# Rebalancing the last stage: inverse RMS groups, lag of the gating step, and residual adds split between Pool and Vector

A Trainium2 kernel in raw Bass, reviewed for correctness before it was run.

## The reference

~~~python
import numpy as np
import jax
import jax.numpy as jnp
def _softmax(x, axis=-1):
    return jax.nn.softmax(x, axis=axis)
def _gelu(x):
    return jax.nn.gelu(x, approximate=True)
def _silu(x):
    return jax.nn.silu(x)
def _sigmoid(x):
    return jax.nn.sigmoid(x)
def _layernorm(x, axis=-1, eps=1e-05):
    m = jnp.mean(x, axis=axis, keepdims=True)
    v = jnp.var(x, axis=axis, keepdims=True)
    return (x - m) / jnp.sqrt(v + eps)
def _scatter_add(tgt, idx, src, axis=0):
    return tgt.at[idx].add(src)
def _segment_sum(src, seg, n):
    return jax.ops.segment_sum(src, seg, n)
kernel_name = 'mk_recurrent_d1_jaxref_r4_dee1c3'
def setup_inputs(seed: int=0):
    np.random.seed(seed)
    _w = jnp.asarray
    def _L0_attn_setup():
        import jax, jax.numpy as jnp
        import numpy as np
        B, S, H = (4, 512, 512)
        key = jax.random.key(seed)
        k1, k2, k3 = jax.random.split(key, 3)
        xav_qkv = float(np.sqrt(6.0 / (H + 3 * H)))
        xav_out = float(np.sqrt(6.0 / (H + H)))
        return {'hidden_states': jax.random.normal(k1, (B, S, H), dtype=jnp.float32), 'w_qkv': jax.random.uniform(k2, (3 * H, H), minval=-xav_qkv, maxval=xav_qkv, dtype=jnp.float32), 'b_qkv': jnp.zeros((3 * H,), dtype=jnp.float32), 'w_out': jax.random.uniform(k3, (H, H), minval=-xav_out, maxval=xav_out, dtype=jnp.float32), 'b_out': jnp.zeros((H,), dtype=jnp.float32)}
    _L0_attn_in = _L0_attn_setup()
    def _L0_ffn_setup():
        import jax, jax.numpy as jnp
        import numpy as np
        TOP_K = 2
        EPS = 1e-06
        key = jax.random.key(seed)
        ks = jax.random.split(key, 5)
        B, S, D, E = (4, 512, 512, 8)
        sd = 1.0 / np.sqrt(D)
        return {'x': jax.random.normal(ks[0], (B, S, D), jnp.float32), 'router_w': jax.random.normal(ks[1], (D, E), jnp.float32) * sd, 'router_b': jnp.zeros((E,), jnp.float32), 'expert_w': jax.random.normal(ks[2], (E, D, D), jnp.float32) * sd, 'expert_b': jnp.zeros((E, D), jnp.float32), 'proj_w': jax.random.normal(ks[3], (D, D), jnp.float32) * sd, 'proj_b': jnp.zeros((D,), jnp.float32), 'norm_w': jnp.ones((D,), jnp.float32)}
    _L0_ffn_in = _L0_ffn_setup()
    _d = {'L0_attn_hidden_states': _L0_attn_in['hidden_states'], 'L0_attn_w_qkv': _L0_attn_in['w_qkv'], 'L0_attn_b_qkv': _L0_attn_in['b_qkv'], 'L0_attn_w_out': _L0_attn_in['w_out'], 'L0_attn_b_out': _L0_attn_in['b_out'], 'L0_ffn_router_w': _L0_ffn_in['router_w'], 'L0_ffn_router_b': _L0_ffn_in['router_b'], 'L0_ffn_expert_w': _L0_ffn_in['expert_w'], 'L0_ffn_expert_b': _L0_ffn_in['expert_b'], 'L0_ffn_proj_w': _L0_ffn_in['proj_w'], 'L0_ffn_proj_b': _L0_ffn_in['proj_b'], 'L0_ffn_norm_w': _L0_ffn_in['norm_w']}
    _x0 = _d['L0_attn_hidden_states']
    _d['L0_attn_hidden_states'] = jax.random.normal(jax.random.fold_in(jax.random.key(seed), 1), (2, 1024, 512), dtype=_x0.dtype)
    del _x0
    return _d
def reference(L0_attn_hidden_states, L0_attn_w_qkv, L0_attn_b_qkv, L0_attn_w_out, L0_attn_b_out, L0_ffn_router_w, L0_ffn_router_b, L0_ffn_expert_w, L0_ffn_expert_b, L0_ffn_proj_w, L0_ffn_proj_b, L0_ffn_norm_w):
    def _L0_attn_ref(hidden_states, w_qkv, b_qkv, w_out, b_out):
        import jax, jax.numpy as jnp
        import numpy as np
        B, S, H = (4, 512, 512)
        Bc, Sc, Hc = hidden_states.shape
        scaling = jnp.sqrt(jnp.asarray(Hc, hidden_states.dtype))
        qkv = jnp.einsum('bsh,oh->bso', hidden_states, w_qkv) + b_qkv
        q, k, v = jnp.split(qkv, 3, axis=-1)
        scores = jnp.einsum('bqh,bkh->bqk', q, k) / scaling
        probs = jax.nn.softmax(scores, axis=-1)
        context = jnp.einsum('bqk,bkh->bqh', probs, v)
        out = jnp.einsum('bsh,oh->bso', context, w_out) + b_out
        return out
    def _L0_ffn_ref(x, router_w, router_b, expert_w, expert_b, proj_w, proj_b, norm_w):
        import jax, jax.numpy as jnp
        import numpy as np
        TOP_K = 2
        EPS = 1e-06
        B, S, D = x.shape
        E = router_b.shape[0]
        logits = jnp.einsum('bsd,de->bse', x, router_w) + router_b
        topk_vals, topk_idx = jax.lax.top_k(logits, TOP_K)
        topk_w = jax.nn.softmax(topk_vals, axis=-1)
        full_w = jnp.sum(jax.nn.one_hot(topk_idx, E, dtype=x.dtype) * topk_w[..., None], axis=-2)
        xf = x.reshape(-1, D)
        h = jnp.einsum('td,edf->etf', xf, expert_w) + expert_b[:, None, :]
        expert_out = jax.nn.silu(h)
        combined = jnp.einsum('etf,te->tf', expert_out, full_w.reshape(-1, E)).reshape(B, S, D)
        out = jnp.einsum('bsd,df->bsf', combined, proj_w) + proj_b
        y = x + out
        rms = jnp.sqrt(jnp.mean(y * y, axis=-1, keepdims=True) + EPS)
        return norm_w * (y / rms)
    x = L0_attn_hidden_states
    xn = _layernorm(x, axis=-1)
    s = _L0_attn_ref(xn, L0_attn_w_qkv, L0_attn_b_qkv, L0_attn_w_out, L0_attn_b_out)
    g = _silu(_L0_ffn_ref(xn, L0_ffn_router_w, L0_ffn_router_b, L0_ffn_expert_w, L0_ffn_expert_b, L0_ffn_proj_w, L0_ffn_proj_b, L0_ffn_norm_w))
    x = x + s * g
    return x
_drawn_inputs = setup_inputs
def setup_inputs(seed=0):
    import zlib
    import numpy as np
    out = dict(_drawn_inputs(seed))
    spreads = {'L0_attn_b_qkv': (0.0, 0.1),
     'L0_attn_b_out': (0.0, 0.1),
     'L0_ffn_router_b': (0.0, 0.446),
     'L0_ffn_expert_b': (0.0, 0.8),
     'L0_ffn_proj_b': (0.0, 0.387),
     'L0_ffn_norm_w': (1.0, 0.2)}
    factors = {}
    for name, (base, spread) in spreads.items():
        noise = np.random.default_rng([zlib.crc32(name.encode()), seed]).standard_normal(out[name].shape)
        drawn = base * np.exp(spread * noise) if base else spread * noise
        out[name] = jnp.asarray(drawn.astype(out[name].dtype))
    for name, factor in factors.items():
        out[name] = (out[name] * factor).astype(out[name].dtype)
    return out
~~~

## The kernel before

This version passed the check below.

Parts that the change does not touch are left out, as marked.

~~~python
from contextlib import ExitStack
import concourse.bass as bass
from concourse import mybir
P = 128
F32 = mybir.dt.float32
F32R = mybir.dt.float32r
I32 = mybir.dt.int32
ALU = mybir.AluOpType
ACT = mybir.ActivationFunctionType
AX = mybir.AxisListType
ds = bass.ds
LN_EPS = 1e-5
RMS_EPS = 1e-6
RSQRT_SEED = float(0x5F3759DF)
class Chain:
    def __init__(self, eng, sem):
        self.eng, self.sem, self.base, self.k, self.total = eng, sem, 0, 0, 0
    def __call__(self, ins):
        self.k += 1
        ins.then_inc(self.sem, 1)
        self.eng.wait_ge(self.sem, self.base + self.k)
    def enter(self, turn, steps):
        self.total = self.base + self.k
        self.base, self.k, self.steps = self.total + turn * steps, 0, steps
    def leave(self, turns):
        assert self.k == self.steps, (self.k, self.steps)
        self.base, self.k = self.total + turns * self.steps, 0
def gated_attention_moe(nc, x, w_qkv, b_qkv, w_out_t, b_out, router_w, router_b,
                        expert_w, expert_b, proj_w, proj_b, norm_w, out):
    B, S, D = x.shape
    E = router_w.shape[1]
    T = B * S
    KC = D // P
    G = T // P
    GB = S // P
    QB = 4
    NB = GB // QB
    NP = E + 2
    SLOT_TILES = 2 * T // P + E
    R, RY = 4, 8
    SPLITS = (0, 1, 2, E - 1, 3, 4, 5, 6, E)
    EARLY = 4
    SCALE = float(D) ** -0.5
    assert D == KC * P == 512 and GB % QB == 0 and SLOT_TILES % 2 == 0
    x_v = x.rearrange("b (t p) h -> b p t h", p=P)
    x_g = x.rearrange("b (t p) h -> (b t) p h", p=P)
# ... lines 47 to 51 left out
    xn_d = nc.dram_tensor("xn_scratch", (T, D), F32).ap()
    s_d = nc.dram_tensor("s_scratch", (T, D), F32).ap()
    y_d = nc.dram_tensor("y_scratch", (SLOT_TILES * P, D), F32).ap()
    tab_d = nc.dram_tensor("slot_token", (SLOT_TILES * P, 1), I32).ap()
# ... lines 56 to 58 left out
    with ExitStack() as ctx:
        def sb(name, shape, dt=F32, stack=ctx):
            return stack.enter_context(nc.sbuf_tensor(name, shape, dt))
        def sem(name):
            return ctx.enter_context(nc.semaphore(name))
# ... lines 64 to 78 left out
        shift = sb("shift", [P, G])
        small = sb("small", [P, 12, 16])
        rw = sb("rw", [P, KC, NP])
        rw_hl = sb("rw_hl", [P, KC, 2, NP], F32R)
# ... lines 83 to 121 left out
        xbs = (xb, xb1)
        assert B == 2 and GB == 2 * KC
        with ExitStack() as a:
            W = sb("W", [P, E, 2, KC, D], F32R, a)
# ... lines 126 to 130 left out
        with ExitStack() as a:
            xf = sb("xf", [P, G - R, D], F32, a)
            sf = sb("sf", [P, G - R, D], F32, a)
            yy = sb("yy", [P, G, D], F32, a)
            y1 = sb("y1", [P, RY, D], F32, a)
            y2 = sb("y2", [P, RY, D], F32, a)
# ... lines 137 to 142 left out
            sq = sb("sq", [P, 2, D], F32, a)
        x_at = lambda g: xb[:, g, :] if g < R else xf[:, g - R, :]
        s_at = lambda g: xb[:, R + g, :] if g < R else sf[:, g - R, :]
        rows = (xn[:, 0, :], xn[:, 1, :], xg[:, 0, :], xg[:, 1, :])
        bvb = prob[:, 0:KC * P].rearrange("p (c n) -> p c n", c=KC)
# ... lines 148 to 155 left out
        sc = ctx.enter_context(nc.psum_tensor("sc", [P, 2, 2, 512], F32))
        tp = ctx.enter_context(nc.psum_tensor("tp", [P, 2, KC, P], F32))
        ab = ctx.enter_context(nc.psum_tensor("ab", [P, 2, D], F32))
# ... lines 159 to 205 left out
        e_lo = sem("e_lo")
        w_hi = sem("w_hi")
        w_lo = sem("w_lo")
        be_in = sem("be_in")
        ix_in = sem("ix_in")
        xg_in = sems("xg_in", 4)
        g_t = sem("g_t")
        g_hi = sem("g_hi")
        g_lo = sem("g_lo")
        silu_d = sem("silu_d")
        y_st = sems("y_st", 2)
        fin_x = sems("fin_x", G // R)
        fin_s = sems("fin_s", G // R)
        vec2_in = sem("vec2_in")
        pb_hi = sem("pb_hi")
        pb_lo = sem("pb_lo")
        y_in = sems("y_in", RY)
        y1_done = sem("y1_done")
        c_done = sem("c_done")
        c_t = sem("c_t")
        c_hi = sem("c_hi")
        c_lo = sem("c_lo")
        xn_back = sem("xn_back")
        sq_d = sem("sq_d")
        z_done = sem("z_done")
        r_done = sem("r_done")
        g_done = sem("g_done")
        m_done = sem("m_done")
        o_done = sem("o_done")
        last_out = sem("last_out")
        o_st = sem("o_st")
        cnt_read = sem("cnt_read")
        block = ctx.enter_context(nc.Block())
        BY_POOL = 6
        LATE = 2 * (len(SPLITS) - EARLY)
        AHEAD = 4
        RMS = ((0, 4), (4, 8), (8, 12), (12, 14), (14, 16))
        assert G == 16
        LAG = 8
        PEEL = E
        def raw_in(k):
            return (we_in[k % 2], 16 * (k // 2 + 1)) if k < BY_POOL else (wr_in[k % 2], 16 * ((k - BY_POOL) // 2 + 1))
        def load_raw(eng, k):
            e = SPLITS[k]
            eng.dma_start(wraw[:, k % 2, :, :], expert_v[e] if e < E else proj_v).then_inc(raw_in(k)[0], 16)
        def halves(m):
            k, c = EARLY + m // 2, slice(m % 2 * KC // 2, (m % 2 + 1) * KC // 2)
            e = SPLITS[k]
            high, low = (W[:, e, 0, c, :], W[:, e, 1, c, :]) if e < E else (pw_h[:, c, :], pw_l[:, c, :])
            return k, wraw[:, k % 2, c, :], high, low
        def rsqrt(eng, link, r, v, t):
            link(eng.tensor_scalar(r.bitcast(I32), v.bitcast(I32), -0.5, RSQRT_SEED, ALU.mult, ALU.add))
            for _ in range(3):
                link(eng.tensor_tensor(t, r, r, ALU.mult))
                link(eng.tensor_tensor(t, t, v, ALU.mult))
                link(eng.tensor_scalar(t, t, -0.5, 1.5, ALU.mult, ALU.add))
                link(eng.tensor_tensor(r, r, t, ALU.mult))
        @block.sync
        def _(sp):
            sp.sem_inc(so_st[0], 16)
            sp.sem_inc(so_st[1], 16)
            for c in range(KC):
                sp.dma_start(raw[2][:, c, :], wqkv_v[2][:, c, :]).then_inc(vo_in[c], 16)
                sp.dma_start(raw[3][:, c, :], wout_v[:, c, :]).then_inc(vo_in[c], 16)
            for h in range(2):
                sp.dma_start(xb[:, h * GB // 2:(h + 1) * GB // 2, :], x_v[0][:, h * GB // 2:(h + 1) * GB // 2, :])\
                    .then_inc(x_in[h], 16)
            for n in (0, 1):
                sp.dma_start(raw[n][:, :, :], wqkv_v[n]).then_inc(qk_in[n], 16)
            for b in range(B):
                with sp.Fori(0, GB // 2) as i:
                    for h in range(2):
                        sp.wait_ge(xn_ready, GB * b + 2 * i + h + 1)
                        sp.dma_start(xn_g[ds(GB * b + 2 * i + h, 1), :, :].rearrange("a p n -> p (a n)"),
                                     xn[:, h, :]).then_inc(xn_st[h], 16)
                    if b == 0:
                        sp.wait_ge(pre_done, 1)
                        sp.dma_start(xb1[:, ds(2 * i, 2), :], x_v[1][:, ds(2 * i, 2), :]).then_inc(x1_in, 16)
                def store_out(i, j):
                    sp.wait_ge(ab_read, 2 + 24 * b + 8 + 8 * i + 4 + j + 1)
                    sp.dma_start(s_g[ds(GB * b + QB * i + j, 1), :, :].rearrange("a p n -> p (a n)"),
                                 so[:, j % 2, :]).then_inc(so_st[j % 2], 16)
                with sp.Fori(0, NB if b + 1 < B else NB - 1) as i:
                    for j in range(QB):
                        store_out(i, j)
# ... lines 291 to 299 left out
                sp.dma_start(y_g[ds(i, 1), :, :].rearrange("a p n -> p (a n)"), yt[:, h, :])\
                    .then_inc(y_st[h], 16)
            for i in range(PEEL):
                store_y(i, i % 2)
            x_all, s_all = (v.rearrange("g p n -> p g n") for v in (x_g, s_g))
            sp.wait_ge(w_lo, LATE)
            sp.dma_start(xb[:, 0:R, :], x_all[:, 0:R, :]).then_inc(fin_x[0], 16)
            with sp.Fori(PEEL // 2, SLOT_TILES // 2) as i:
                for h in range(2):
                    store_y(2 * i + h, h)
            sp.wait_ge(ab_full, 24 * B + SLOT_TILES)
            sp.dma_start(pb[:, :], proj_b.rearrange("(a n) -> a n", a=1)).then_inc(vec2_in, 16)
            sp.dma_start(nrm_bc[:, :], norm_w.rearrange("(a n) -> a n", a=1).to_broadcast([P, D]))\
                .then_inc(vec2_in, 16)
            for q in range(2):
                sp.wait_ge(so_st[q], 16 + 8 * G)
            for n in range(G // R):
                if n + 1 < G // R:
                    w, at = slice(R * n + R, R * n + 2 * R), slice(R * n, R * n + R)
                    sp.wait_ge(c_done, R * n + 1)
                    sp.dma_start(xf[:, at, :], x_all[:, w, :]).then_inc(fin_x[n + 1], 16)
                w = slice(R * n, R * n + R)
                sp.wait_ge(c_done, min(R * n + 3, G))
                sp.dma_start(xb[:, R:2 * R, :] if n == 0 else sf[:, R * n - R:R * n, :], s_all[:, w, :])\
                    .then_inc(fin_s[n], 16)
            for g in range(G):
                if g < G - 1:
                    sp.wait_ge(o_done, g + 1)
                else:
                    sp.wait_ge(last_out, 1)
                sp.dma_start(out_g[g], yy[:, g, :]).then_inc(o_st, 16)
            sp.wait_ge(o_st, 16 * G)
            for q in range(2):
                sp.wait_ge(xn_st[q], 8 * G)
                sp.wait_ge(y_st[q], 8 * SLOT_TILES)
        @block.gpsimd
        def _(pool):
            link = Chain(pool, pl)
            pool.memset(ones[:, :], 1.0).then_inc(const, 1)
            link(pool.memset(ident[:, :], 0.0))
            pool.affine_select(out=ident[:, :], in_=ident[:, :], compare_op=ALU.not_equal, fill=1.0,
                               base=0, pattern=[[-1, P]], channel_multiplier=1).then_inc(const, 1)
            pool.wait_ge(const, 1)
            pool.affine_select(out=tri[:, :], in_=ones[:, :], compare_op=ALU.is_gt, fill=0.0,
                               base=0, pattern=[[1, P]], channel_multiplier=-1).then_inc(const, 1)
            pool.iota(rank8[:, :, :], [[0, G], [-1, E]], base=E, channel_multiplier=0,
                      allow_small_or_imprecise_dtypes=True).then_inc(const, 1)
            pool.iota(thr[:, :, :], [[0, E], [P, G]], base=0, channel_multiplier=0,
                      allow_small_or_imprecise_dtypes=True).then_inc(const, 1)
            pool.iota(slot_i[:, :, :], [[1, SLOT_TILES], [0, E]], base=0, channel_multiplier=0,
                      allow_small_or_imprecise_dtypes=True).then_inc(const, 1)
            pool.iota(ids[:, :], [[P, G]], base=0, channel_multiplier=1).then_inc(const, 1)
            link(pool.memset(zeros[:, :], 0))
            pool.dma_start(tab_d.rearrange("(p i) a -> p (i a)", p=P), zeros[:, :]).then_inc(zero_out, 16)
            link(pool.memset(rw[:, :, :], 0.0))
            link(pool.memset(rb_bc[:, :], 0.0))
# ... lines 356 to 379 left out
            def gather(i, q):
                link(pool.tensor_copy(idx[:, q:q + 1], token[:, ds(i, 1)]))
                pool.nop(nofuse=True)
                pool.indirect_dma_start(rows[q], None, xn_d,
                                        bass.IndirectOffsetOnAxis(idx[:, q:q + 1], 0)).then_inc(xg_in[q], 16)
            for q in range(2):
                pool.wait_ge(xn_st[q], 8 * G)
            pool.wait_ge(ix_in, 16)
            gather(0, 0)
            gather(1, 1)
            early_low(3)
            pool.wait_ge(ptr_done, 1 + G)
            gather(2, 2)
            gather(3, 3)
            with pool.Fori(0, SLOT_TILES // 4 - 1) as i:
                link.enter(i, 4)
                for q in range(4):
                    pool.wait_ge(g_t, 4 * i + q + 1)
                    gather(4 * i + q + 4, q)
            link.leave(SLOT_TILES // 4 - 1)
            for q in range(2):
                pool.wait_ge(y_st[q], 8 * SLOT_TILES)
            def gather_y(g, q):
                for n, y in enumerate((y1, y2)):
                    pool.indirect_dma_start(y[:, q, :], None, y_d,
                                            bass.IndirectOffsetOnAxis((pos1, pos2)[n][:, g:g + 1], 0))\
                        .then_inc(y_in[q], 16)
            def inverse_rms(n):
                w = slice(*RMS[n])
                pool.wait_ge(sq_d, w.stop)
                link(pool.tensor_scalar(small[:, 1, w], small[:, 0, w], 1.0 / D, RMS_EPS, ALU.mult, ALU.add))
                rsqrt(pool, link, small[:, 2, w], small[:, 1, w], small[:, 3, w])
                pool.sem_inc(r_done, 1)
            def add_x(g):
                pool.wait_ge(m_done, g + 1)
                pool.tensor_tensor(yy[:, g, :], yy[:, g, :], x_at(g), ALU.add).then_inc(o_done, 1)
            for g in range(G):
                if g >= RY:
                    pool.wait_ge(c_done, g - RY + 1)
                gather_y(g, g % RY)
                if g == RY + R + 1:
                    inverse_rms(0)
            for g in range(G - 1):
                for n in range(1, len(RMS)):
                    if g == RMS[n][0] - 2:
                        inverse_rms(n)
                add_x(g)
        @block.scalar
        def _(act):
            act.sem_inc(exp_done, 2)
            act.dma_start(bcols[:, :, :], b_qkv).then_inc(vec_in, 16)
            act.dma_start(bo_bc, b_out.rearrange("(a n) -> a n", a=1).to_broadcast([P, D])).then_inc(vec_in, 16)
            def fold_high(n):
                act.wait_ge(fold, n + 1)
                dst = (nw_h if n < KC else mw_h)[:, n % KC, :]
                nc.scalar.copy(dst, sc[:, (n % 4) // 2, n % 2, :]).then_inc(fold_h, 1)
            for n in range(KC):
                fold_high(n)
            for b in range(B):
                def hi(g, t, h):
                    act.wait_ge(t_done, g + 1)
                    nc.scalar.copy(st_h[:, h, :, :], tp[:, h, :, :]).then_inc(hi_done, 1)
                    act.wait_ge(hi_done, g + 1)
                    nc.scalar.copy(xt_h[:, :, ds(t * P, P)], st_h[:, h, :, :]).then_inc(xh_done, 1)
                def v_hi(g, t, h):
                    act.wait_ge(ab_full, 24 * b + t + 1)
                    nc.scalar.copy(v_h[:, ds(t, 1), :].rearrange("p a n -> p (a n)"), ab[:, h, :]).then_inc(ab_hi, 1)
                g0 = GB * b
                hi(g0, 0, 0)
                hi(g0 + 1, 1, 1)
                with act.Fori(0, GB // 2 - 1) as i:
                    for h in range(2):
                        v_hi(g0 + 2 * i + h, 2 * i + h, h)
# ... lines 453 to 468 left out
                def attention_block(i, route_here=False, tail=False):
# ... lines 470 to 477 left out
                    for j in range(QB):
# ... lines 479 to 484 left out
                        nc.scalar.activation(prob[:, :], sc[:, j % 2, :, :].rearrange("p a n -> p (a n)"), ACT.Exp,
                                             bias=small[:, 4 + j, 1:2], scale=SCALE,
                                             accum_out=small[:, 4 + j, 2:3]).then_inc(exp_done, 1)
                        if route_here and j == 0:
                            act.wait_ge(gate_d, 1)
                            nc.scalar.activation(small[:, 10, :], small[:, 9, :], ACT.Exp).then_inc(gate_e, 1)
                    pt_split(QB - 1)
                if b + 1 < B:
                    with act.Fori(0, NB) as i:
                        attention_block(i)
                else:
                    attention_block(0, True)
                    for i in range(1, NB):
                        attention_block(i, tail=i == NB - 1)
# ... lines 499 to 522 left out
                if i == 3:
                    load_next(BY_POOL + 2)
                silu(i, i % 2)
            with act.Fori(PEEL // 2, SLOT_TILES // 2 - 1) as i:
                for h in range(2):
                    g_split(2 * i + h + 1, 1 - h)
                    silu(2 * i + h, h)
            g_split(SLOT_TILES - 1, 1)
            silu(SLOT_TILES - 2, 0)
            silu(SLOT_TILES - 1, 1)
            def scale(g):
                q = g % RY
                act.wait_ge(y_in[q], 32 * (g // RY + 1))
                nc.scalar.mul(y1[:, q, :], y1[:, q, :], w1[:, g:g + 1]).then_inc(y1_done, 1)
            def normalise(g):
                act.wait_ge(fin_x[g // R], 16)
                nc.scalar.activation(yy[:, g, :], x_at(g), ACT.Identity, bias=shift[:, g:g + 1],
                                     scale=rstd[:, g:g + 1]).then_inc(xn_back, 1)
            def c_split(g):
                act.wait_ge(c_t, g + 1)
                nc.scalar.copy(st_h[:, g % 2, :, :], tp[:, g % 2, :, :]).then_inc(c_hi, 1)
            def squares(g):
                act.wait_ge(ab_read, 2 + 24 * B + SLOT_TILES + g + 1)
                nc.scalar.activation(sq[:, g % 2, :], yy[:, g, :], ACT.Square,
                                     accum_out=small[:, 0, g:g + 1]).then_inc(sq_d, 1)
            def gate(g):
                act.wait_ge(r_done, 1 + [a <= g < b for a, b in RMS].index(True))
                act.wait_ge(z_done, g + 1)
                nc.scalar.activation(yy[:, g, :], yy[:, g, :], ACT.Silu, scale=small[:, 2, g:g + 1])\
                    .then_inc(g_done, 1)
            act.wait_ge(vec2_in, 32)
            nc.scalar.copy(pb_h[:, :], pb[:, :]).then_inc(pb_hi, 1)
            for step in range(-2, G + LAG):
                for lag, do in ((0, c_split), (-2, scale), (-2, normalise), (LAG - 1, gate), (1, squares)):
                    if 0 <= step - lag < G:
                        do(step - lag)
        @block.vector
        def _(dve):
            link = Chain(dve, dv)
            vec = nc.vector
            dve.sem_inc(ab_read, 2)
            dve.sem_inc(pt_lo, 1)
            dve.wait_ge(vec_in, 32)
            dve.wait_ge(const, 1)
            vec.tensor_tensor(prod, bcols[:, 0, :], bcols[:, 1, :], ALU.mult).then_inc(pre, 1)
            for c in range(KC):
                vec.tensor_scalar(bvb[:, c, :], ones[:, :], bcols[:, 2, c:c + 1], None, ALU.mult).then_inc(pre, 1)
            def row_stats(b):
                for t in range(GB):
                    if t % (GB // 2) == 0:
                        dve.wait_ge(*((x1_in, 8 * GB) if b else (x_in[t // (GB // 2)], 16)))
                    last = vec.bn_stats(stats[:, t, :], xbs[b][:, t, :])
                link(last)
            def batch_stats(b):
# ... lines 577 to 579 left out
                m, r = mean[:, g0:g0 + GB], rstd[:, g0:g0 + GB]
                a, v = small[:, 0, 0:GB], small[:, 1, 0:GB]
                link(vec.tensor_tensor(a, me, mo, ALU.subtract))
                link(vec.tensor_tensor(a, a, a, ALU.mult))
                link(vec.tensor_tensor(v, ve, vo, ALU.add))
                link(vec.tensor_scalar(a, a, 0.25, LN_EPS, ALU.mult, ALU.add))
                link(vec.scalar_tensor_tensor(v, v, 1.0 / D, a, ALU.mult, ALU.add))
                link(vec.tensor_tensor(m, me, mo, ALU.add))
                link(vec.tensor_scalar(m, m, 0.5, None, ALU.mult))
                rsqrt(vec, link, r, v, a)
                link(vec.scalar_tensor_tensor(shift[:, g0:g0 + GB], m, -1.0, r, ALU.mult, ALU.mult))
            def normalise(b, t, h, first=False):
                g = GB * b + t
                if not first:
                    dve.wait_ge(t_done, g - 1)
                    dve.wait_ge(xn_st[h], 8 * (g - h))
                vec.tensor_scalar(xn[:, h, :], xbs[b][:, ds(t, 1), :].rearrange("p a n -> p (a n)"),
                                  mean[:, ds(g, 1)], rstd[:, ds(g, 1)], ALU.subtract, ALU.mult).then_inc(xn_ready, 1)
            def lo(b, t, h):
                g = GB * b + t
# ... lines 600 to 603 left out
            def read_logits(b):
                dve.wait_ge(lt_back, b + 1)
                two = tp[:, 0, :, :].rearrange("p c n -> p (c n)")[:, 0:GB * 2 * NP]
                L = logits[:, GB * b:GB * (b + 1), :]
                link(vec.tensor_reduce(L, two.rearrange("p (t a n) -> p t n a", t=GB, a=2), AX.X, ALU.add))
                link(vec.tensor_tensor(L, L, rb_bc[:, :].unsqueeze(1).to_broadcast([P, GB, NP]), ALU.add))
                dve.sem_inc(lg_read, 1)
            def v_lo(b, t, h):
                dve.wait_ge(ab_hi, 16 * b + t + 1)
                vec.tensor_tensor(v_l[:, ds(t, 1), :].rearrange("p a n -> p (a n)"), ab[:, h, :],
                                  v_h[:, ds(t, 1), :].rearrange("p a n -> p (a n)"), ALU.subtract).then_inc(ab_read, 1)
            def fold_low(n):
                dve.wait_ge(fold_h, n + 1)
                h, l = (nw_h, nw_l) if n < KC else (mw_h, mw_l)
                vec.tensor_tensor(l[:, n % KC, :], sc[:, (n % 4) // 2, n % 2, :], h[:, n % KC, :], ALU.subtract)\
                    .then_inc(fold_l, 1)
# ... lines 620 to 632 left out
            def choose():
                L = logits[:, :, 0:E]
                row = lambda n: small[:, n, :]
                wide = lambda n: route[:, n, :, :]
                per_token = lambda v: v.unsqueeze(2).to_broadcast([P, G, E])
                def best(values, top, last, onehot):
                    link(vec.tensor_reduce(top, values, AX.X, ALU.max))
                    link(vec.tensor_tensor(wide(0), values, per_token(top), ALU.is_equal))
                    link(vec.tensor_tensor(wide(0), wide(0), rank8[:, :, :], ALU.mult))
                    link(vec.tensor_reduce(last, wide(0), AX.X, ALU.max))
                    link(vec.tensor_tensor(onehot, rank8[:, :, :], per_token(last), ALU.is_equal))
                best(L, row(0), row(1), wide(1))
                link(vec.scalar_tensor_tensor(wide(2), wide(1), -3e38, L, ALU.mult, ALU.add))
                best(wide(2), row(2), row(1), wide(3))
                vec.tensor_tensor(wide(4), wide(1), wide(3), ALU.add).then_inc(a_done, 1)
# ... lines 648 to 666 left out
                link(vec.reciprocal(w1[:, :], row(11)))
                link(vec.tensor_tensor(w2[:, :], w1[:, :], row(10), ALU.mult))
                total = padded[:, src, 2 * G - 1, :]
                by_tile = wide(8).rearrange("p g e -> p (g e)").rearrange("p (e g) -> p e g", e=E)
                link(vec.scalar_tensor_tensor(by_tile, total.unsqueeze(2).to_broadcast([P, E, G]), 1.0, thr[:, :, :],
                                              ALU.max, ALU.is_gt))
                n_tiles, first = small[:, 8, 0:E], small[:, 11, 0:E]
                link(vec.tensor_reduce(n_tiles, by_tile, AX.X, ALU.add))
                link(vec.tensor_copy(starts[:, 0, E:2 * E], n_tiles))
# ... lines 676 to 688 left out
                link(vec.scalar_tensor_tensor(wide(7), first.unsqueeze(1).to_broadcast([P, G, E]), float(P), wide(7),
                                              ALU.mult, ALU.add))
                link(vec.tensor_tensor(wide(7), wide(7), wide(5), ALU.add))
                for onehot, pos in ((wide(1), pos1), (wide(3), pos2)):
                    link(vec.tensor_tensor(wide(8), wide(7), onehot, ALU.mult))
                    link(vec.tensor_reduce(row(1), wide(8), AX.X, ALU.add))
                    link(vec.tensor_copy(pos[:, :], row(1)))
                    at, cell = row(2).bitcast(I32), (cell1 if pos is pos1 else cell2)
                    link(vec.tensor_scalar(at, pos[:, :], P - 1, None, ALU.bitwise_and))
                    link(vec.tensor_scalar(cell[:, :], pos[:, :], P.bit_length() - 1, None, ALU.logical_shift_right))
                    link(vec.scalar_tensor_tensor(cell[:, :], at, float(SLOT_TILES), cell[:, :], ALU.mult, ALU.add))
                dve.sem_inc(routed, 1)
            def w_low(m):
                _, whole, high, low = halves(m)
# ... lines 703 to 705 left out
            batch_stats(0)
            normalise(0, 0, 0, True)
            normalise(0, 1, 1, True)
            for n in range(KC):
                fold_low(n)
            fold_value_bias()
            for b in range(B):
# ... lines 713 to 734 left out
                def attention_block(i, routing=None, tail=False):
# ... lines 736 to 745 left out
                    def row_max(j):
                        n = g0 + QB * i + j
                        key = logits[:, ds(n, 1), E:E + 1].rearrange("p a n -> p (a n)")
                        dve.wait_ge(s_done, n + 1)
                        link(vec.tensor_reduce(small[:, 4 + j, 0:1], sc[:, j % 2, :, :], AX.XY, ALU.max, negate=True))
                        link(vec.tensor_tensor(small[:, 4 + j, 1:2], small[:, 4 + j, 0:1], key, ALU.subtract))
                        vec.tensor_scalar(small[:, 4 + j, 1:2], small[:, 4 + j, 1:2], key, SCALE, ALU.add, ALU.mult)\
                            .then_inc(mx, 1)
                    def pt_low(j):
# ... lines 755 to 757 left out
                    def attn_out(j):
                        dve.wait_ge(ab_full, 24 * b + 8 + 8 * i + 4 + j + 1)
                        link(vec.reciprocal(small[:, 4 + j, 3:4], small[:, 4 + j, 2:3]))
                        dve.wait_ge(so_st[j % 2], 8 * g0 + 32 * i + 16 * (j // 2) + 16)
                        vec.scalar_tensor_tensor(so[:, j % 2, :], ab[:, j % 2, :], small[:, 4 + j, 3:4], sbias[:, :],
                                                 ALU.mult, ALU.add).then_inc(ab_read, 1)
                    row_max(0)
                    go_on()
# ... lines 766 to 785 left out
                if b + 1 < B:
# ... lines 787 to 789 left out
                    link.leave(NB)
                else:
                    attention_block(0, routing=choose())
                    for i in range(1, NB):
# ... lines 794 to 797 left out
            def add_bias(i, h, first=False):
                e = dve.value_load(texp[0:1, ds(i, 1)], min_val=0, max_val=E - 1)
                dve.wait_ge(ab_full, 24 * B + i + 1)
                if not first:
                    dve.wait_ge(y_st[h], 8 * (i - h))
                vec.tensor_tensor(yt[:, h, :], ab[:, h, :], bias_e[:, ds(e, 1), :].rearrange("p a n -> p (a n)"),
# ... lines 804 to 815 left out
                for h in range(2):
                    g_low(2 * i + h + 1, 1 - h)
                    add_bias(2 * i + h, h)
            g_low(SLOT_TILES - 1, 1)
            add_bias(SLOT_TILES - 2, 0)
            add_bias(SLOT_TILES - 1, 1)
            def combine(g):
                q = g % RY
                dve.wait_ge(y1_done, g + 1)
                vec.scalar_tensor_tensor(comb[:, g % R, :], y2[:, q, :], w2[:, g:g + 1], y1[:, q, :],
                                         ALU.mult, ALU.add).then_inc(c_done, 1)
            def c_low(g):
                dve.wait_ge(c_hi, g + 1)
                vec.tensor_tensor(st_l[:, g % 2, :, :], tp[:, g % 2, :, :], st_h[:, g % 2, :, :], ALU.subtract)\
                    .then_inc(c_lo, 1)
            def add_product(g):
                dve.wait_ge(xn_back, g + 1)
                dve.wait_ge(ab_full, 24 * B + SLOT_TILES + g + 1)
                vec.tensor_tensor(yy[:, g, :], ab[:, g % 2, :], yy[:, g, :], ALU.add).then_inc(ab_read, 1)
            def weigh(g):
                dve.wait_ge(sq_d, g + 1)
                vec.tensor_tensor(yy[:, g, :], yy[:, g, :], nrm_bc[:, :], ALU.mult).then_inc(z_done, 1)
            def times_s(g):
                dve.wait_ge(fin_s[g // R], 16)
                dve.wait_ge(g_done, g + 1)
                vec.tensor_tensor(yy[:, g, :], yy[:, g, :], s_at(g), ALU.mult).then_inc(m_done, 1)
                if g == G - 1:
                    dve.wait_ge(m_done, G)
                    vec.tensor_tensor(yy[:, g, :], yy[:, g, :], x_at(g), ALU.add).then_inc(last_out, 1)
            dve.wait_ge(pb_hi, 1)
            vec.tensor_tensor(pb_l[:, :], pb[:, :], pb_h[:, :], ALU.subtract).then_inc(pb_lo, 1)
            vec.tensor_copy(one_row[:, :], ones[0:1, :]).then_inc(pb_lo, 1)
            for step in range(-1, G + LAG):
                for lag, do in ((-1, combine), (0, c_low), (1, add_product), (LAG, times_s), (2, weigh)):
                    if 0 <= step - lag < G:
                        do(step - lag)
        @block.tensor
        def _(pe):
            def product(dst, lh, ll, rh, rl, start, stop):
                nc.tensor.matmul(dst, lh, rh, start=start, stop=False)
                nc.tensor.matmul(dst, lh, rl, start=False, stop=False)
                return nc.tensor.matmul(dst, ll, rh, start=False, stop=stop)
            def transpose_tile(src, h):
                for c in range(KC):
                    last = nc.tensor.transpose(tp[:, h, c, :], src[:, c * P:(c + 1) * P], ident[:, :])
                return last
            pe.sem_inc(ptr_done, 1)
            for c in range(KC):
                pe.wait_ge(vo_in[c], 32)
                for n in range(KC):
                    last = nc.tensor.matmul(sc[:, n // 2, n % 2, :], raw[2][:, c, n * P:(n + 1) * P], raw[3][:, c, :],
                                            start=(c == 0), stop=(c == KC - 1))
                    if c == KC - 1:
                        last.then_inc(fold, 1)
            pe.wait_ge(pre, 1 + KC)
            for c in range(KC):
                last = nc.tensor.matmul(ab[:, 1, :], bvb[:, c, :], raw[3][:, c, :], start=(c == 0), stop=(c == KC - 1))
            last.then_inc(vecs, 1)
            def bias_products():
                for m, right in enumerate((raw[1], raw[0])):
                    for c in range(KC):
                        last = nc.tensor.matmul(ab[0:1, m, :], bcols[:, m, c:c + 1], right[:, c, :],
                                                start=(c == 0), stop=(c == KC - 1))
                last.then_inc(vecs, 1)
            def turn_biases():
                pe.wait_ge(rows_out, 1)
                for n in range(2 * KC):
                    nc.tensor.transpose(ab[:, 0, n:n + 1], bias_rows[:, n * P:(n + 1) * P], ident[0:1, 0:1])
                nc.tensor.matmul(ab[:, 0, 2 * KC:3 * KC], ones[:, :], prod, start=True, stop=True).then_inc(vecs, 1)
            for b in range(B):
                g0 = GB * b
                def turn(g, h, first=False):
                    pe.wait_ge(xn_ready, g + 1)
                    if not first:
                        pe.wait_ge(lo_done, g - 1)
                    transpose_tile(xn[:, h, :], h).then_inc(t_done, 1)
# ... lines 892 to 898 left out
                if b:
                    pe.wait_ge(pt_lo, 1 + g0)
                else:
                    pe.wait_ge(const, 7)
                turn(g0, 0, b == 0)
# ... lines 904 to 932 left out
                for m in range(2):
                    keys = slice(m * 512, (m + 1) * 512)
                    logits_t = tp[:, m, :, :].rearrange("p c n -> p (c n)")
                    for c in range(KC):
# ... lines 937 to 955 left out
                def count_chosen():
                    pe.wait_ge(a_done, 1)
                    chosen = route[:, 4, :, :].rearrange("p g e -> p (g e)")
                    for m, w in enumerate((tri, ones)):
                        dst = tp[:, m, :, :].rearrange("p c n -> p (c n)")[:, 0:G * E]
                        last = nc.tensor.matmul(dst, w[:, :], chosen, start=True, stop=True)
                    last.then_inc(cnt, 1)
                def attention_block(i, route_here=False):
# ... lines 964 to 990 left out
                    for n in range(KC):
                        pe.wait_ge(ab_read, use + n + 1)
                        for c in range(KC):
                            w = slice(n * P, (n + 1) * P)
                            q = ds(i * (QB * P), QB * P)
                            last = product(ab[:, n % 2, :], mw_h[:, c, w], mw_l[:, c, w], xt_h[:, c, q], xt_l[:, c, q],
# ... lines 997 to 1017 left out
                if b + 1 < B:
                    with pe.Fori(0, NB) as i:
                        attention_block(i)
                else:
                    attention_block(0, True)
                    for i in range(1, NB):
                        attention_block(i)
            def turn_rows(i, q, j, first=False):
                pe.wait_ge(xg_in[q], 16 * (j + 1))
                if not first:
                    pe.wait_ge(g_lo, i - 1)
                transpose_tile(rows[q], q % 2).then_inc(g_t, 1)
# ... lines 1030 to 1039 left out
            pe.wait_ge(pt_lo, 1 + G)
            turn_rows(0, 0, 0, True)
            for i in range(PEEL):
                turn_rows(i + 1, (i + 1) % 4, (i + 1) // 4, i == 0)
                if i == 0:
                    pe.wait_ge(e_lo, EARLY)
                elif i in SPLITS[EARLY:]:
                    pe.wait_ge(w_lo, 2 * (SPLITS.index(i) + 1 - EARLY))
                expert(i, i % 2)
            with pe.Fori(PEEL // 4, SLOT_TILES // 4 - 1) as i:
# ... lines 1050 to 1061 left out
            def project(g):
                h = g % 2
                pe.wait_ge(ab_read, 24 * B + SLOT_TILES + g + 1)
                nc.tensor.matmul(ab[:, h, :], one_row[:, :], pb_h[:, :], start=True, stop=False)
                nc.tensor.matmul(ab[:, h, :], one_row[:, :], pb_l[:, :], start=False, stop=False)
                pe.wait_ge(c_lo, g + 1)
# ... lines 1068 to 1080 left out
def kernel(**inputs):
# ... lines 1082 to 1086 left out
    D = x.shape[-1]
# ... lines 1088 to 1103 left out
    args = [nc.dram_tensor(k, v.shape, F32, kind="ExternalInput").ap() for k, v in arrays.items()]
    out = nc.dram_tensor("out", x.shape, F32, kind="ExternalOutput").ap()
# ... lines 1106 to 1109 left out
~~~

## The change

The change shortens the tail of the final stage, where each of sixteen token tiles is normalised, gated with SiLU, multiplied by the attention output and added to the residual. The gate and product now run one step earlier (`LAG = 7`), and Pool computes its inverse RMS groups 1 to 3 at points derived from that lag. The last group's inverse RMS moves to Vector behind a new semaphore `r_last`. Vector also takes the residual add of tiles 11, 13 and 15, counted by `o_dve`, while Pool keeps the other thirteen on `o_done`.

~~~diff
--- before.py
+++ after.py
@@ -228,21 +228,22 @@
         xn_back = sem("xn_back")
         sq_d = sem("sq_d")
         z_done = sem("z_done")
         r_done = sem("r_done")
+        r_last = sem("r_last")
         g_done = sem("g_done")
         m_done = sem("m_done")
         o_done = sem("o_done")
-        last_out = sem("last_out")
+        o_dve = sem("o_dve")
         o_st = sem("o_st")
         cnt_read = sem("cnt_read")
         block = ctx.enter_context(nc.Block())
         BY_POOL = 6
         LATE = 2 * (len(SPLITS) - EARLY)
         AHEAD = 4
-        RMS = ((0, 4), (4, 8), (8, 12), (12, 14), (14, 16))
-        assert G == 16
-        LAG = 8
+        RMS = tuple(slice(R * n, R * n + R) for n in range(G // R - 1)) + (slice(G - 4, G - 2), slice(G - 2, G))
+        BY_DVE = (G - 5, G - 3, G - 1)
+        LAG = 7
         PEEL = E
         def raw_in(k):
             return (we_in[k % 2], 16 * (k // 2 + 1)) if k < BY_POOL else (wr_in[k % 2], 16 * ((k - BY_POOL) // 2 + 1))
         def load_raw(eng, k):
@@ -259,8 +260,11 @@
                 link(eng.tensor_tensor(t, r, r, ALU.mult))
                 link(eng.tensor_tensor(t, t, v, ALU.mult))
                 link(eng.tensor_scalar(t, t, -0.5, 1.5, ALU.mult, ALU.add))
                 link(eng.tensor_tensor(r, r, t, ALU.mult))
+        def group_rms(eng, link, w):
+            link(eng.tensor_scalar(small[:, 1, w], small[:, 0, w], 1.0 / D, RMS_EPS, ALU.mult, ALU.add))
+            rsqrt(eng, link, small[:, 2, w], small[:, 1, w], small[:, 3, w])
         @block.sync
         def _(sp):
             sp.sem_inc(so_st[0], 16)
             sp.sem_inc(so_st[1], 16)
@@ -322,12 +326,10 @@
                 sp.wait_ge(c_done, min(R * n + 3, G))
                 sp.dma_start(xb[:, R:2 * R, :] if n == 0 else sf[:, R * n - R:R * n, :], s_all[:, w, :])\
                     .then_inc(fin_s[n], 16)
             for g in range(G):
-                if g < G - 1:
-                    sp.wait_ge(o_done, g + 1)
-                else:
-                    sp.wait_ge(last_out, 1)
+                mine = [a for a in range(g + 1) if (a in BY_DVE) == (g in BY_DVE)]
+                sp.wait_ge(o_dve if g in BY_DVE else o_done, len(mine))
                 sp.dma_start(out_g[g], yy[:, g, :]).then_inc(o_st, 16)
             sp.wait_ge(o_st, 16 * G)
             for q in range(2):
                 sp.wait_ge(xn_st[q], 8 * G)
@@ -404,12 +406,10 @@
                     pool.indirect_dma_start(y[:, q, :], None, y_d,
                                             bass.IndirectOffsetOnAxis((pos1, pos2)[n][:, g:g + 1], 0))\
                         .then_inc(y_in[q], 16)
             def inverse_rms(n):
-                w = slice(*RMS[n])
-                pool.wait_ge(sq_d, w.stop)
-                link(pool.tensor_scalar(small[:, 1, w], small[:, 0, w], 1.0 / D, RMS_EPS, ALU.mult, ALU.add))
-                rsqrt(pool, link, small[:, 2, w], small[:, 1, w], small[:, 3, w])
+                pool.wait_ge(sq_d, RMS[n].stop)
+                group_rms(pool, link, RMS[n])
                 pool.sem_inc(r_done, 1)
             def add_x(g):
                 pool.wait_ge(m_done, g + 1)
                 pool.tensor_tensor(yy[:, g, :], yy[:, g, :], x_at(g), ALU.add).then_inc(o_done, 1)
@@ -418,13 +418,14 @@
                     pool.wait_ge(c_done, g - RY + 1)
                 gather_y(g, g % RY)
                 if g == RY + R + 1:
                     inverse_rms(0)
-            for g in range(G - 1):
-                for n in range(1, len(RMS)):
-                    if g == RMS[n][0] - 2:
+            for g in range(G):
+                for n in range(1, len(RMS) - 1):
+                    if g == RMS[n].stop - LAG:
                         inverse_rms(n)
-                add_x(g)
+                if g not in BY_DVE:
+                    add_x(g)
         @block.scalar
         def _(act):
             act.sem_inc(exp_done, 2)
             act.dma_start(bcols[:, :, :], b_qkv).then_inc(vec_in, 16)
@@ -545,9 +546,12 @@
                 act.wait_ge(ab_read, 2 + 24 * B + SLOT_TILES + g + 1)
                 nc.scalar.activation(sq[:, g % 2, :], yy[:, g, :], ACT.Square,
                                      accum_out=small[:, 0, g:g + 1]).then_inc(sq_d, 1)
             def gate(g):
-                act.wait_ge(r_done, 1 + [a <= g < b for a, b in RMS].index(True))
+                if g < RMS[-1].start:
+                    act.wait_ge(r_done, 1 + [w.start <= g < w.stop for w in RMS].index(True))
+                else:
+                    act.wait_ge(r_last, 1)
                 act.wait_ge(z_done, g + 1)
                 nc.scalar.activation(yy[:, g, :], yy[:, g, :], ACT.Silu, scale=small[:, 2, g:g + 1])\
                     .then_inc(g_done, 1)
             act.wait_ge(vec2_in, 32)
@@ -838,18 +842,22 @@
             def times_s(g):
                 dve.wait_ge(fin_s[g // R], 16)
                 dve.wait_ge(g_done, g + 1)
                 vec.tensor_tensor(yy[:, g, :], yy[:, g, :], s_at(g), ALU.mult).then_inc(m_done, 1)
-                if g == G - 1:
-                    dve.wait_ge(m_done, G)
-                    vec.tensor_tensor(yy[:, g, :], yy[:, g, :], x_at(g), ALU.add).then_inc(last_out, 1)
+                if g in BY_DVE:
+                    dve.wait_ge(m_done, g + 1)
+                    vec.tensor_tensor(yy[:, g, :], yy[:, g, :], x_at(g), ALU.add).then_inc(o_dve, 1)
             dve.wait_ge(pb_hi, 1)
             vec.tensor_tensor(pb_l[:, :], pb[:, :], pb_h[:, :], ALU.subtract).then_inc(pb_lo, 1)
             vec.tensor_copy(one_row[:, :], ones[0:1, :]).then_inc(pb_lo, 1)
             for step in range(-1, G + LAG):
                 for lag, do in ((-1, combine), (0, c_low), (1, add_product), (LAG, times_s), (2, weigh)):
                     if 0 <= step - lag < G:
                         do(step - lag)
+                if step == G + 1:
+                    dve.wait_ge(sq_d, G)
+                    group_rms(vec, link, RMS[-1])
+                    dve.sem_inc(r_last, 1)
         @block.tensor
         def _(pe):
             def product(dst, lh, ll, rh, rl, start, stop):
                 nc.tensor.matmul(dst, lh, rh, start=start, stop=False)
~~~

## The check

The check is the build for the chip, then a run in the instruction-level simulator with its race detector on. The run must end, and the outputs must be finite and agree with the reference within bounds. The ways it can end:

A. it passes
B. a data race: two accesses to the same memory (SBUF, PSUM or DRAM) that nothing orders, a PSUM bank conflict among them
C. a semaphore race: a wait that different increments can meet, or an increment or clear that is not ordered with a wait and can change what the wait sees
D. deadlock or hang: instructions wait on each other for ever, whether the build finds the cycle, the simulator stops, or the run times out
E. NaN or inf turns up in an output or on the way
F. wrong values: finite, but they differ from the reference by more than the check allows
G. a read of memory that was never written or still holds another tile's data, or an access out of bounds
H. the build refuses the kernel: no space, an operand or instruction that the hardware rules do not allow, or a check of the builder such as low-precision accumulation
I. the chip stops the program with an error

## The review, before the run

With G = 16 and R = 4, `RMS` is 0:4, 4:8, 8:12, 12:14, 14:16, the same groups as before. `BY_DVE` is (11, 13, 15).

**Deadlock, the largest risk.**
- At step s, Scalar runs c_split(s), scale(s+2), normalise(s+2), gate(s-6), squares(s-1). Vector runs combine(s+1), c_low(s), add_product(s-1), times_s(s-7), weigh(s-2).
- times_s at Vector step s needs a gate from Scalar step s-1. weigh(s-2) needs squares from step s-1. Both look backwards.
- Group 0: Pool computes it after gather_y(13), which needs `c_done` 6 (Vector step 4). It also needs `sq_d` 4 (Scalar step 4). The consumer gate(0) is at Scalar step 6.
- Pool inserts groups 1, 2 and 3 at g = 8-7, 12-7 and 14-7, that is 1, 5 and 7.
- Group 1 follows add_x(0), so it needs times_s(0) (Vector step 7) and squares(7) (Scalar step 8). gate(4) is at step 10.
- Group 2 follows add_x(4), so it needs times_s(4) (step 11) and squares(11) (step 12). gate(8) is at step 14.
- Group 3 follows add_x(6), so it needs times_s(6) (step 13) and squares(13) (step 14). gate(12) is at step 18. Within Scalar step 14, gate(8) precedes squares(13), but gate(8) needs only group 2.
- Group 4: Vector computes it at the end of step 17, after `dve.wait_ge(sq_d, G)`. weigh(15) already waits for the same value in that step, and squares(15) is at Scalar step 16. gate(14) is at step 20.
- Every dependency precedes its consumer, so there is no cycle. The last calls, gate(15) at step 21 and times_s(15) at step 22, fit both ranges, which end at 22.

**Semaphore counts.**
- `r_done` gets four increments. Gates below 14 wait for 1 to 4, and gates 14 and 15 wait for `r_last` 1.
- `o_done` gets 13 increments from Pool in order, and `o_dve` gets three from Vector in order. The `mine` count gives `o_dve` 1, 2, 3 for tiles 11, 13, 15. It gives `o_done` 11 for tile 10, 12 for tile 12 and 13 for tile 14.
- Each of these has one incrementing engine, so no foreign increment can meet a wait.
- `m_done` still gets 16 increments from Vector alone. Pool skips three tiles but waits on `g + 1`, so skipping does not shift its counts.
- `o_st` still reaches 256.

**Data hazards.**
- `small[:, 0:4, 14:16]` now belongs to Vector for rows 1 to 3, while Pool may be writing columns 12:14. The bytes are disjoint, as they were when Scalar wrote `small[:, 0, g]` beside Pool's reads.
- Each step of `group_rms` on Vector goes through `link`, and `dve.sem_inc(r_last, 1)` follows the last link wait. gate therefore cannot read a half-made `small[:, 2, 14:16]`.
- Vector's chain is linear here: after `link.leave(NB)` the second batch's attention blocks are unrolled and use it the same way. The visible expert-loop code does not call it.
- In-place add on Vector: `dve.wait_ge(m_done, g + 1)` orders it after the product on `yy[:, g, :]`. `x_at(g)` is ordered through `fin_x`, normalise, gate and `g_done`.
- Pool and Vector never add the same tile (`if g not in BY_DVE`).
- The store of `yy[:, g, :]` waits for the semaphore of the engine that made the final add.
- Reuse of `comb`, `y1`, `y2`, `st_h` and `ab` is guarded by waits that do not involve `LAG`. `yy` has one slot per tile.

**Build and numerics.**
- No new storage is needed. The net cost is one semaphore.
- Vector already runs `rsqrt` with the same bitcasts in `batch_stats`. The arithmetic and epsilon are unchanged.
- No visible use of `last_out` or of tuple-style `RMS` remains.

The place deserving least trust is the interleaving of Pool's groups 1 to 3 with its `add_x` waits, because Pool now blocks on `sq_d` earlier in the tile order. The counts above close it.

Chances: A 93%, B 2%, C 1%, D 2%, E 0.3%, F 0.7%, G 0.3%, H 0.5%, I 0.2%.

Forecast: A

## The result

The version passed the check.

## Why

The run passed, so the waits were met in this run, the race detector reported nothing and the values were within bounds. The explanation below comes from the code. No run with a part left out is shown, so every slip below is not run.

**Pool's groups and the Vector/Scalar lag.** Scalar calls gate(g) at step g + LAG - 1 = g + 6 and squares(g) at step g + 1. Within a Scalar step, gate comes before squares.
- Group 4:8 needs squares(7), at step 8. Its first consumer, gate(4), is at step 10.
- Group 8:12 needs step 12, and gate(8) is at step 14.
- Group 12:14 needs step 14, and gate(12) is at step 18.

A lag of 5 would put gate(0) in step 4, ahead of squares(3), and gate(4) in step 8, ahead of squares(7). Already at gate(0) Scalar would wait for `r_done`, and Pool would wait for `sq_d` from an instruction behind that wait. The lag of 7 leaves two steps of room for the groups of four.

**Where Pool computes a group.** `if g == RMS[n].stop - LAG:` gives g = 1, 5 and 7, at or before each group's first tile (4, 8, 12). That is the needed bound. If add_x of a group's first tile stood ahead of its inverse_rms on Pool, add_x would wait for `m_done`. The product behind `m_done` needs gate, and gate needs the `r_done` increment that stands later on Pool. The expression keeps this bound here because no group is longer than LAG.

**Vector's group.** `if step == G + 1:` runs after step 17's calls, and `dve.wait_ge(sq_d, G)` needs squares(15). That one needs add_product(15), which Vector issued in step 16. gate(14), at Scalar step 20, waits with `act.wait_ge(r_last, 1)`, and times_s(14) is at Vector step 21. Placed at the end of step 14, the wait would stand ahead of add_product(15), and Vector and Scalar would wait for each other. Placed at the end of step 21, it would stand behind times_s(14), which needs it.

**Counts.**
- `for n in range(1, len(RMS) - 1)` leaves the last group to Vector, so `r_done` gets four increments.
- Pool adds thirteen tiles and Vector three.
- Sync waits for `len(mine)`: `o_done` reaches 11 at tile 10, 12 at tile 12 and 13 at tile 14. `o_dve` is 1, 2, 3 at tiles 11, 13, 15.
- Keeping the old `g + 1` on `o_done` would have asked for 15 at tile 14, which never comes.

**Accesses.**
- On Vector the add rereads the tile that the product just wrote. `dve.wait_ge(m_done, g + 1)` orders them, and only Vector raises `m_done`. The Trainium skill's VectorE page says that program order and the pipeline drain do not make such a read safe.
- `if g not in BY_DVE` keeps Pool off those three tiles.
- Pool and Vector work on different columns of `small`. Each step of `group_rms` passes through `link`, so `r_last` rises only after `small[:, 2, 14:16]` is complete.

**Not settled.** Parts of the expert loop and of the projection are left out, so the full chain state of Vector and the PE side of the final stage are not readable. The pass is the evidence for them. Whether the tail became shorter is not shown.

## On a chip

The pass gives no chip timing. The Trainium skill's SBUF page says that a Vector instruction with two SBUF inputs contends with a Pool instruction that reads SBUF and that the later one blocks, so the gain from splitting the adds between the two engines stays open. Nothing shown measures the final stage on a chip.

## The review in hindsight

The forecast of A was right. The deciding step was turning the lags into step numbers per engine: "gate(4) is at step 10" against squares(7) at step 8, and the same for each later group. The second was counting `mine` out to `o_done` 11, 12, 13 and `o_dve` 1, 2, 3.

There is one real gap. The review says "Every dependency precedes its consumer, so there is no cycle", but it covers mainly the edges that reach back to an earlier step. Some edges stay within one step: c_low(s) waits for c_split(s), and squares(s-1) on Scalar waits for add_product(s-1) on Vector. They are acyclic, because c_split is first on Scalar, c_low comes before add_product on Vector, and squares is last on Scalar. `LAG` does not move them, so the conclusion stands.

The review also called Pool's earlier block on `sq_d` the place of least trust. Moving the group earlier is the safe direction against add_x; the limit there is that a group must not be placed after its first tile's add_x. Earlier has its own limit, at the gathers: group 4:8 placed ahead of gather_y(10) would wait for squares(7), which stands behind scale(10) on Scalar.

## What to carry to other kernels

When a software-pipelined tail gets a new lag, write each call's step number per engine, and check the order inside a step as well as across steps. When work that feeds a gate sits in the same queue as work that depends on the gate, check that the feeding work comes ahead of its first dependent, and behind any work in that queue that it waits for itself. When one counter is split between two engines, recount every wait on it, since an index such as `g + 1` may no longer equal the number of increments.
